# A change to a kernel

A Trainium2 kernel in raw Bass. Each change is traced through the code before it is run; then its result is given, and at the end why.

## The inputs

From the reference program:

~~~python
kernel_name = 'mk_cond_seq_d4_seqx_r8_f69d2c'
~~~

The reference program's inputs, by name, type and shape:

~~~text
x: float32 [64, 32, 128]
condB_safetyscore: float32 [64]
itok_B_6_14: int32 [64]
itok_B_0_7: int32 [64]
condB_theta: float32 [64]
condB_phi: float32 [64]
L0_cond_U: float32 [128, 32]
L0_cond_V: float32 [128, 32]
L0_cond_safety_bias: float32 [128]
L0_cond_gate_w1: float32 [32, 128]
L0_cond_gate_b1: float32 [32]
L0_cond_gate_w2: float32 [1, 32]
L0_cond_gate_b2: float32 [1]
L0_cond_resp_w: float32 [128, 32]
L0_cond_resp_b: float32 [128]
L1_cond_ln_g: float32 [128]
L1_cond_ln_b: float32 [128]
L1_cond_subj_emb: float32 [32, 64]
L1_cond_hyp_w1: float32 [64, 128]
L1_cond_hyp_b1: float32 [128]
L1_cond_hyp_w2: float32 [128, 128]
L1_cond_hyp_b2: float32 [128]
L1_cond_sty_w1: float32 [128, 64]
L1_cond_sty_b1: float32 [64]
L1_cond_sty_w2: float32 [64, 256]
L1_cond_sty_b2: float32 [256]
L1_cond_router_w: float32 [128, 8]
L1_cond_exp_w1: float32 [8, 128, 512]
L1_cond_exp_b1: float32 [8, 512]
L1_cond_exp_w2: float32 [8, 512, 128]
L1_cond_exp_b2: float32 [8, 128]
L2_cond_Wi: float32 [8, 128, 512]
L2_cond_bi: float32 [8, 512]
L2_cond_Wo: float32 [8, 512, 128]
L2_cond_bo: float32 [8, 128]
L2_cond_gamma: float32 [8, 128]
L2_cond_beta: float32 [8, 128]
~~~

## The kernel

This version passes the check below. Parts that the changes do not touch are left out, as marked.

~~~python
import concourse.bass as bass
from concourse import mybir
from contextlib import ExitStack
import itertools
F32, BF16, F16, I32 = mybir.dt.float32, mybir.dt.bfloat16, mybir.dt.float16, mybir.dt.int32
ALU, ACT, AX = mybir.AluOpType, mybir.ActivationFunctionType, mybir.AxisListType
P = 128
D = 128
NS, T = 64, 32
NT = NS * T
TILES = NT // P
SPT = P // T
GT = 4
GROUPS = TILES // GT
GW = GT * P
SPG = GT * SPT
R = 32
PK = 8
VO = 64
E = 8
FF = 512
FC = FF // P
SUBJ, SE, SH = 32, 64, 128
NB1 = 2 * TILES + E - 1
NB2 = (NS + E * (SPT - 1)) // SPT
LAG = 2
LEAD = 3
EARLY = 4
RING = 4
CHUNK = 13
FINISH = {10: (0,), 11: (1,), 13: (2,), 14: (3,), 15: (4,), 16: (5,), 17: (6,), 18: (7,), 19: (8,), 21: (9,)}
TURN_LATE = 2
SKIP = 2 * NT
EPS_GS, EPS_LN, EPS_T, EPS_SP, EPS_L2 = 1e-8, 1e-5, 1e-8, 1e-8, 1e-12
PI = 3.141592653589793
PI2_HI, PI2_LO = 6.28125, 2 * PI - 6.28125
ROUND = 12582912.0
ROUNDP = 128.0 * ROUND
LOWEST = -3.0e38
def cond_seq_kernel(nc, x, score, ids1, ids2, theta, phi, U, V, safety_bias, gate_w1, gate_b1, gate_w2,
                    gate_b2, resp_w, resp_b, ln_g, ln_b, subj_emb, hyp_w1, hyp_b1, hyp_w2, hyp_b2,
                    sty_w1, sty_b1, sty_w2, sty_b2, router_w, exp_w1, exp_b1, exp_w2, exp_b2,
                    Wi, bi, Wo, bo, gamma2, beta2, out):
    ctx = ExitStack()
    with ctx:
        def sb(name, shape, dt=F32):
            return ctx.enter_context(nc.sbuf_tensor(name, shape, dt))
        def sem(name):
            return ctx.enter_context(nc.semaphore(name))
# ... lines 50 to 59 left out
        boT = sb("boT", [P, NB2])
        gb = sb("gb", [P, NB2, 2, D])
        QU = sb("QU", [P, P])
        QV = sb("QV", [P, P])
        half = sb("half", [P, P])
        gram = sb("gram", [P, P])
        PANEL = (PK + 1) * R
# ... lines 67 to 112 left out
        after = sb("after", [P, P], BF16)
# ... lines 114 to 122 left out
        mhalf = sb("mhalf", [P, 4])
# ... lines 124 to 128 left out
        X = tiles_of(big[:, 0:NT])
# ... lines 130 to 136 left out
        hdram = nc.dram_tensor("h_rows", [NT, D], F32).ap()
        edram = nc.dram_tensor("expert_rows", [NB1 * P, D], F32).ap()
# ... lines 139 to 163 left out
        M = sb("M", [D, D])
# ... lines 165 to 213 left out
        samp = sb("samp", [1, NB2 * SPT], I32)
# ... lines 215 to 232 left out
        st2, mv2 = sb("st2", [P, 2, 6]), sb("mv2", [P, NB2, 2])
        ve2, rs2 = (sb(n, [P, NB2]) for n in ("ve2", "rs2"))
        YF = 3 * NT + P
        yc, ysn, btmp0, btmp1 = (big[:, YF + k * D:YF + (k + 2) * D].rearrange("p (j d) -> p j d", d=D) for k in (0, 2, 4, 6))
        x2 = big[:, YF + 8 * D:YF + (8 + RING) * D].rearrange("p (r d) -> p r d", d=D)
        yn = w2[:].rearrange("p e c d -> p (e c d)")[:, 0:NB2 * D].rearrange("p (j d) -> p j d", d=D)
        yo = w1[:].rearrange("p e f -> p (e f)")[:, 0:NB2 * D].rearrange("p (j d) -> p j d", d=D)
        ps = [ctx.enter_context(nc.psum_tensor(f"bank{i}", [P, 512], F32)) for i in range(8)]
        def registers(engine, row, top):
            return nc.values_load_multi_w_load_instructions(row, (engine,), min_val=0, max_val=top,
                                                             skip_runtime_bounds_check_because="clamped where it is made")[1]
        ON_ACT, ON_PE, ON_SP = mybir.EngineType.Activation, mybir.EngineType.PE, mybir.EngineType.SP
        def vec(v, n=P):
            return v.rearrange("(p o) -> p o", o=1)
        IDS = [(id2row[:], ids2.partition_broadcast(NS)), (id2[:], vec(ids2)), (id1[:], ids1.partition_broadcast(SUBJ))]
        SMALL = [(gw1[:], gate_w1), (rw[:], resp_w), (gb2[:], gate_b2.partition_broadcast(NS)),
# ... lines 249 to 257 left out
        ROWS = [(brow[:, 0, :], exp_b1), (brow[:, 1, :], bi), (bo8[:], bo)]
        FIRST_IOTAS = [(pidxi[:], [[0, 1]], 0, 1), (qio[:], [[1, SPT], [0, T]], 0, 0), (io64[:], [[1, NS]], 0, 0),
                       (pidx[:], [[0, 1]], 0, 1), (tokv[:], [[0, T]], 0, T)]
        SORT_IOTAS = [(iob[:], [[1, NB1]], 0, 0), (sstep[:], [[SPT, TILES]], 0, 0)]
        IOTAS = [(io88[:], [[1, SPT], [SPT, NB2]], 0, 0), (sback[:], [[0, 1]], -NS, 1), (tokb2[:], [[0, T]], -SKIP, T),
# ... lines 263 to 266 left out
        GS_BUSY, LOGIT_BUSY, STYLE_BUSY, MAP_BUSY = 2, 11, 1, 5
        GS_XT = (8, 9, 10, 11, 12, 13, 14, 16, 17, 18, 19, 20, 21, 21, 22, 22)
        GS_MLP = (13, 18, 20, 22, 25, 27)
        GS_RESP = (24, 26, 28, 29)
        RESP_BANK = (1, 2, 6, 7)
        CT_BANK = (4, 5, 1, 2)
        C_BANK = (0, 3, 6, 7)
        N_SMALL, N_ROWS = len(SMALL), len(ROWS)
        N_FIRST = 3 + len(FIRST_IOTAS)
        N_MEAN = N_FIRST + 7
        N_SORT = N_MEAN + 3 + len(SORT_IOTAS)
        N_CONST = N_SORT + 12 + len(IOTAS)
        (ld_uv, ld_ids, ld_small, ld_w2, ld_w1, ld_wo, ld_rows, consts, act_own, dve_own, pool_own, gs_zero, gs_gram, gram_ready,
         gs_z, gs_rep, gs_outer, piv_ready, gs_root, gs_norm, t_ready, tn_ready, foldB_sb, gs_mask, pooled_sb, xt_ps, xt_sb, pooled_ps, sid_ready, side_ps, side_sb, crow_ready, fold_ps, fold_sb,
         style_exp, z_exp, str_in, str_ps, resp_ps, x1_ready, var_ready, std_ready, nmr_ready, h0A_ready, h0B_ready,
         ct_ps, c_ps, tvar_ps, sq_ready, tvar_ready, tstd_ready, h_scaled, h_ready, last_ready, key_ready, perm_ready, mapx_ps, mapx_ready, logit_ps, hrow_ps,
         hrow_sb, h_stored, logit_shift, logit_exp, onehots, rank_ps, places, eqb_ready, tok_ready, bexp2_ready, map_in,
         map_ps, map_ready, a2_ready, rank2_ps, oh88_ready, map2_ps, map2_ready, ang_ready, trig_ready,
         trig8_ready, trigt_ready, trig_ps, gb_ready, cst2_ready, x2pad_ready, abs_ready, lohi_ready, rows_ready, rows_zero, hgb_ready, bexp_ready, bias_ps, bias_ready, row_T_ps, row_T_sb,
         up_ps, hidA_sb, hidB_sb, down_ps, es_ready, x2_ready, xT2_ps, xT2_sb, up2_ps, hid2_sb, down2_ps,
         ve2_ready, rs2_ready, yo_ready, x_half, b_stats, b_aggr, n_yg, n_sum, turned) = map(sem, """
         ld_uv ld_ids ld_small ld_w2 ld_w1 ld_wo ld_rows consts act_own dve_own pool_own gs_zero gs_gram gram_ready
         gs_z gs_rep gs_outer piv_ready gs_root gs_norm t_ready tn_ready foldB_sb gs_mask pooled_sb xt_ps xt_sb pooled_ps sid_ready side_ps side_sb crow_ready fold_ps fold_sb style_exp z_exp
         str_in str_ps resp_ps x1_ready var_ready std_ready nmr_ready h0A_ready h0B_ready ct_ps c_ps tvar_ps
         sq_ready tvar_ready tstd_ready h_scaled h_ready last_ready key_ready perm_ready mapx_ps mapx_ready logit_ps hrow_ps hrow_sb h_stored logit_shift logit_exp
         onehots rank_ps places eqb_ready tok_ready bexp2_ready map_in map_ps map_ready a2_ready rank2_ps oh88_ready
         map2_ps map2_ready ang_ready trig_ready trig8_ready trigt_ready trig_ps gb_ready cst2_ready x2pad_ready abs_ready lohi_ready rows_ready rows_zero hgb_ready bexp_ready bias_ps bias_ready
         row_T_ps row_T_sb up_ps hidA_sb hidB_sb down_ps es_ready x2_ready xT2_ps
         xT2_sb up2_ps hid2_sb down2_ps ve2_ready rs2_ready yo_ready x_half b_stats b_aggr n_yg n_sum turned""".split())
        hg_ready = [sem(f"hg_ready{i}") for i in range(RING)]
        es_stored = [sem(f"es_stored{i}") for i in range(RING)]
        x_ready = [sem(f"x_ready{i}") for i in range(RING)]
        ylo_ready = [sem(f"ylo_ready{i}") for i in range(RING)]
        yhi_ready = [sem(f"yhi_ready{i}") for i in range(RING)]
        w1_ready = sem("w1_ready")
        b2_ready = [sem(f"b2_ready{i}") for i in range(RING)]
        wi_ready = [sem(f"wi_ready{i}") for i in range(RING)]
        yo_stored, last_stored = sem("yo_stored"), sem("last_stored")
        block = ctx.enter_context(nc.Block())
        def blocks(n, step):
            for j in range(n):
                step(j, j % RING)
        def g128(t, g):
            return t[:, g * GT:(g + 1) * GT]
        def up_weights2(e):
            return Wi[bass.ds(e, 1), :, :].rearrange("e d f -> (e d) f")
        def row_of(t, e):
            return t[:, bass.ds(e, 1), :].rearrange("p o d -> p (o d)")
        def over_tokens(g):
            return hT[:, g * GW:(g + 1) * GW].rearrange("p (s t) -> p s t", t=T), slice(g * SPG, (g + 1) * SPG)
        def spread(t, ss):
            return t[:, ss].unsqueeze(2).to_broadcast([P, SPG, T])
        @block.sync
        def _(sp):
            sp.dma_start(QU[:, 0:R], U).then_inc(ld_uv, 16)
            sp.dma_start(QV[:, VO:VO + R], V).then_inc(ld_uv, 16)
            for dst, src in IDS:
                sp.dma_start(dst, src).then_inc(ld_ids, 16)
            for dst, src in SMALL:
                sp.dma_start(dst, src).then_inc(ld_small, 16)
            for dst, src in ROWS:
                sp.dma_start(dst, src).then_inc(ld_rows, 16)
            sp.wait_ge(gs_zero, 1)
            for b in range(0, NB1, RING):
                n = min(RING, NB1 - b)
                sp.dma_start(edram[b * P:(b + n) * P, :].rearrange("(r p) d -> p r d", p=P), es[:, 0:n, :]).then_inc(rows_zero, 16)
            for r in range(RING):
                sp.wait_ge(x_ready[r], 16 * (TILES // RING))
            sp.dma_start(w2[:], exp_w2.rearrange("e (c p) d -> p e c d", p=P)).then_inc(ld_w2, 16)
            sp.dma_start(w1[:], exp_w1.rearrange("e d f -> d e f")).then_inc(ld_w1, 16)
            sp.dma_start(wo[:], Wo.rearrange("e (c p) d -> p e c d", p=P)).then_inc(ld_wo, 16)
            def norm_rows(j):
                e = expert2[j]
                for k, rows in enumerate((gamma2, beta2)):
                    sp.dma_start(gb[:, j, k, :],
                                 rows[bass.ds(e, 1), :].rearrange("e d -> (e d)").partition_broadcast(P)).then_inc(gb_ready, 16)
            sp.wait_ge(oh88_ready, 1)
            expert2 = registers(ON_SP, bex2i[0:1, 0:NB2], E - 1)
            for j in range(NB2):
                norm_rows(j)
            sp.wait_ge(rows_zero, 16 * ((NB1 + RING - 1) // RING))
            for g in range(GROUPS):
                sp.wait_ge(hrow_sb, g + 1)
                sp.dma_start(hdram[g * GW:(g + 1) * GW, :].rearrange("(i p) d -> p i d", p=P),
                             g128(hrow, g)).then_inc(h_stored, 16)
            some = []
            def bias_rows(b, r):
                if b % CHUNK == 0:
                    some[:] = registers(ON_SP, bexi[0:1, b:min(b + CHUNK, NB1)], E - 1)
                e = some[b % CHUNK]
                if b >= RING:
                    sp.wait_ge(es_ready, b - RING + 1)
                sp.dma_start(b2blk[:, r, :],
                             exp_b2[bass.ds(e, 1), :].rearrange("e d -> (e d)").partition_broadcast(P)).then_inc(b2_ready[r], 16)
            def store(b, r):
                sp.wait_ge(es_ready, b + 1)
                sp.dma_start(edram[b * P:(b + 1) * P, :], es[:, r % RING, :]).then_inc(es_stored[r % RING], 16)
            def first_weights2(b):
                e = expert2[b - NB1 + RING]
                sp.wait_ge(up_ps, b + 1)
                sp.dma_start(ws[:, b % RING, :], up_weights2(e)).then_inc(wi_ready[b % RING], 16)
            def step1(b, r):
                store(b, r)
                if NB1 - RING <= b + 1 < NB1:
                    first_weights2(b + 1)
                if b + RING < NB1:
                    bias_rows(b + RING, r)
            sp.wait_ge(places, 1)
            for b in range(RING):
                bias_rows(b, b)
            blocks(NB1, step1)
            def out_of_block(j):
                samples = nc.values_load_multi_w_load_instructions(samp[0:1, SPT * j:SPT * (j + 1)], (ON_SP,))[1]
                sp.wait_ge(yo_ready, j // 2 + 1)
                for q, sample in enumerate(samples):
                    sp.dma_start(out[bass.ds(sample, 1), :, :].rearrange("s t d -> (s t) d"),
                                 yo[q * T:(q + 1) * T, j, :], bounds_check="skip_entire_dma").then_inc(yo_stored, 16)
            for j in range(1, NB2, 2):
                out_of_block(j)
            sp.wait_ge(yo_stored, 16 * SPT * (NB2 // 2))
            sp.wait_ge(last_stored, 16 * (NB2 // 2))
        @block.gpsimd
        def _(pool):
            count = [0]
            def const(ins):
                count[0] += 1
                ins.then_inc(consts, 1)
                pool.wait_ge(consts, count[0])
            const(pool.memset(pan[0][:, PK, :], 0.0))
            const(pool.affine_select(out=pan[0][:, PK, :], in_=pan[0][:, PK, :], compare_op=ALU.not_equal, fill=1.0, base=0,
                                     pattern=[[-1, R]], channel_multiplier=1))
            const(pool.affine_select(out=pan[0][:, PK, :], in_=pan[0][:, PK, :], compare_op=ALU.not_equal, fill=1.0, base=-VO,
# ... lines 399 to 404 left out
            def link(ins):
                steps[0] += 1
                ins.then_inc(pool_own, 1)
                pool.wait_ge(pool_own, steps[0])
# ... lines 409 to 426 left out
            def gather_x(i):
                if i >= RING:
                    pool.wait_ge(x_ready[i % RING], 16 * (i // RING))
                pool.indirect_dma_start(
                    out=X[:, i, :], out_offset=None, in_=x.rearrange("s t d -> (s t) d"),
                    in_offset=bass.IndirectOffsetOnAxis(ap=mapx[:, i:i + 1], axis=0)).then_inc(x_ready[i % RING], 16)
            pool.wait_ge(mapx_ready, 1)
            for i in range(RING):
# ... lines 435 to 514 left out
            pool.wait_ge(map_ready, 1)
            def power(m, pairs):
                some = slice(2 * m, 2 * (m + pairs))
                pool.wait_ge(ve2_ready, m + pairs)
                pool.tensor_tensor(rs2[:, some], ve2[:, some], mhalf[:, 0:2 * pairs], ALU.pow).then_inc(rs2_ready, pairs)
            counts = []
            for b in range(NB1):
                if b >= RING:
                    pool.wait_ge(row_T_ps, b - RING + 1)
                pool.indirect_dma_start(
                    out=hg[:, b % RING, :], out_offset=None, in_=hdram,
                    in_offset=bass.IndirectOffsetOnAxis(ap=map1[:, b:b + 1], axis=0)).then_inc(hg_ready[b % RING], 16)
                if b == RING:
                    pool.wait_ge(lohi_ready, 1)
# ... lines 529 to 532 left out
            def gather_y(i, k):
                done = (ylo_ready, yhi_ready)[k][i % RING]
                if i >= RING:
                    pool.wait_ge(done, 16 * (i // RING))
                pool.indirect_dma_start(
                    out=yg[:, i, k, :], out_offset=None, in_=edram,
                    in_offset=bass.IndirectOffsetOnAxis(ap=lohi[:, k, i:i + 1], axis=0)).then_inc(done, 16)
            def rows_out(j):
                pool.wait_ge(yo_ready, j // 2 + 1)
                pool.indirect_dma_start(
                    out=out.rearrange("s t d -> (s t) d"), in_=yo[:, j, :], in_offset=None,
                    out_offset=bass.IndirectOffsetOnAxis(ap=map2[:, j:j + 1], axis=0),
                    bounds_check=NT - 1, oob_is_err=False).then_inc(last_stored, 16)
            def rows_stored(k):
                for r in range(RING):
                    pool.wait_ge(es_stored[r], counts[k * RING + r])
                pool.sem_inc(rows_ready, 1)
                pool.wait_ge(rows_ready, k + 1)
            rows_stored(0)
            for i in range(EARLY):
                gather_y(i, 0)
            rows_stored(1)
            for i in range(TILES):
                if i > RING:
                    pool.wait_ge(xT2_ps, i - RING)
                if i >= EARLY:
                    gather_y(i, 0)
                gather_y(i, 1)
                if i == 11:
                    power(0, 2)
                if i == 14:
                    power(2, 2)
            power(4, 2)
            rows_out(0)
            rows_out(2)
            power(6, 1)
            rows_out(4)
            rows_out(6)
            power(7, 1)
            rows_out(8)
            rows_out(10)
            power(8, 1)
            rows_out(12)
            power(9, 1)
            rows_out(14)
            rows_out(16)
            power(10, 1)
            rows_out(18)
            rows_out(20)
        @block.scalar
        def _(act):
            def token_std(g):
                ss = slice(g * SPG, (g + 1) * SPG)
                act.wait_ge(tvar_ready, g + 1)
                act.activation(trs[:, ss], tve[:, ss], ACT.Sqrt).then_inc(tstd_ready, 1)
            def square(g):
                act.wait_ge(c_ps, g + 1)
                act.activation(sq[:, g * GT:(g + 1) * GT, :], ps[C_BANK[g]][:].rearrange("p (i d) -> p i d", d=D),
                               ACT.Square).then_inc(sq_ready, 1)
            def layer_norm(g):
                act.wait_ge(nmr_ready, g + 1)
                for t in range(g * GT, g * GT + GT // 2):
                    last = act.activation(h0[:, t, :], x1r[:, t, 0:D], ACT.Identity, bias=nmr[:, t:t + 1],
                                          scale=rstd[:, t:t + 1])
                last.then_inc(h0A_ready, 1)
            def columns_of_x(g):
                act.wait_ge(xt_ps, g + 1)
                act.activation(xT[:, g * GW:(g + 1) * GW], ps[RESP_BANK[g]][:], ACT.Copy).then_inc(xt_sb, 1)
            def beside(i):
                if i == 14:
# ... lines 603 to 605 left out
                    act.activation(rwT[:], ps[5][0:R, P:2 * P], ACT.Copy)
                elif i == 15:
                    columns_of_x(0)
                elif i == 16:
                    act.activation(kut[:, 1, :], ps[5][0:R, 2 * P:3 * P], ACT.Copy)
                    act.activation(seN[:], ps[5][0:NS, 3 * P:3 * P + SE], ACT.Copy).then_inc(side_sb, 1)
                elif i == 17:
                    columns_of_x(1)
                elif i == 19:
                    act.wait_ge(side_ps, 2)
                    act.activation(kut[:, 0, :], ps[5][0:R, 2 * P:3 * P], ACT.Copy)
                    act.activation(seT[:], ps[5][0:SE, 0:NS], ACT.Copy).then_inc(side_sb, 1)
                elif i == 21:
                    act.wait_ge(side_ps, 3)
                    act.activation(hypT[:], ps[5][:, 0:NS], ACT.Relu, bias=col[:, c_hb1:c_hb1 + 1]).then_inc(side_sb, 1)
                elif i == 22:
                    columns_of_x(2)
                elif i == 23:
                    act.wait_ge(side_ps, 4)
                    act.activation(hyp2T[:], ps[5][:, 0:NS], ACT.Identity, bias=col[:, c_hb2:c_hb2 + 1]).then_inc(side_sb, 1)
# ... lines 626 to 673 left out
            def rows_copy(g):
                act.wait_ge(hrow_ps, g + 1)
                act.activation(g128(hrow, g), ps[4 + g % 2][:].rearrange("p (i d) -> p i d", d=D),
                               ACT.Copy).then_inc(hrow_sb, 1)
# ... lines 678 to 690 left out
            def hidden(b, r):
                u = r % 2
                act.wait_ge(up_ps, b + 1)
                if b >= 2:
                    act.wait_ge(down_ps, b - 1)
                for c in range(FC // 2):
                    last = act.activation(hid[:, u, c, :], ps[2 + u][:, c * P:(c + 1) * P], ACT.Relu,
                                          bias=bh1[:, c, b:b + 1])
                last.then_inc(hidA_sb, 1)
                if b + RING - 1 < NB1:
                    weights1(b + RING - 1, (r + RING - 1) % RING)
            def weights1(b, r):
                if b % CHUNK == 0:
                    some[:] = registers(ON_ACT, bexi[0:1, b:min(b + CHUNK, NB1)], E - 1)
                e = some[b % CHUNK]
                if b >= RING:
                    act.wait_ge(up_ps, b - RING + 1)
                act.activation(ws[:, r, :], row_of(w1, e), ACT.Copy).then_inc(w1_ready, 1)
# ... lines 709 to 717 left out
            def columns2(i):
                act.wait_ge(xT2_ps, i + 1)
                if i == 0:
                    act.wait_ge(row_T_sb, NB1)
                act.activation(x2T[:, i * P:(i + 1) * P], ps[i % 2][:, 0:P], ACT.Copy).then_inc(xT2_sb, 1)
            def residual2(j, r):
                act.wait_ge(xT2_sb, min(j, TILES - 1) + 1)
                if j >= 2:
                    act.wait_ge(down2_ps, j - 1)
                act.activation(hgb[:, j % 2, :], x2T[:, bass.ds(starts2[j], P)], ACT.Identity, bias=boT[:, j:j + 1]).then_inc(hgb_ready, 1)
            def hidden2(j, r):
                u = r % 2
                act.wait_ge(up2_ps, j + 1)
                for c in range(FC):
                    last = act.activation(hid[:, u, c, :], ps[2 + 2 * (c // 2) + u][:, c % 2 * P:(c % 2 + 1) * P], ACT.Gelu,
                                          bias=bh2[:, c, j:j + 1])
                last.then_inc(hid2_sb, 1)
                if j + RING < NB2:
                    w = (NB1 + j) % RING
                    act.dma_start(ws[:, w, :], up_weights2(expert2[j + RING])).then_inc(wi_ready[w], 16)
            act.activation(gelu0, mhalf[:, 0:2], ACT.Gelu)
            expert2 = registers(ON_ACT, bex2i[0:1, 0:NB2], E - 1)
            starts2 = registers(ON_ACT, cst2[0:1, 0:NB2], NT)
            act.wait_ge(x2pad_ready, 1)
            act.wait_ge(down_ps, NB1)
            columns2(0)
            residual2(0, 0)
            columns2(1)
            hidden2(0, 0)
            for j in range(NB2 - 1):
                if j + LAG < TILES:
                    columns2(j + LAG)
                residual2(j + 1, (j + 1) % RING)
                hidden2(j + 1, (j + 1) % RING)
        @block.tensor
        def _(pe):
            mm = pe.matmul
            def columns_of_x(t):
                g = t // GT
                pe.wait_ge(x_ready[t % RING], 16 * (t // RING + 1))
                m = pe.transpose(ps[RESP_BANK[g]][:, t % GT * P:(t % GT + 1) * P], X[:, t, :], ident[:])
                if t % GT == GT - 1:
                    m.then_inc(xt_ps, 1)
                m = mm(ps[3][:, t * SPT:(t + 1) * SPT], X[:, t, :], mean4[:], start=True, stop=True)
                if t == TILES - 1:
                    m.then_inc(pooled_ps, 1)
            def side(n):
                if n:
                    pe.wait_ge(side_sb, n)
                if n == 0:
# ... lines 768 to 772 left out
                    last = mm(ps[5][0:NS, 3 * P:3 * P + SE], sid[:], emb[:], start=True, stop=True)
                elif n == 1:
                    mm(ps[5][0:R, 2 * P:3 * P], QU[0:R, 0:R], rwT[:], start=True, stop=True)
                    last = mm(ps[5][0:SE, 0:NS], seN[:], perm[:], start=True, stop=True)
                elif n == 2:
                    last = mm(ps[5][:, 0:NS], hw1[:], seT[:], start=True, stop=True)
                elif n == 3:
                    last = mm(ps[5][:, 0:NS], hw2[:], hypT[:], start=True, stop=True)
                elif n == 4:
                    pe.wait_ge(pooled_sb, 1)
                    mm(ps[5][0:SH // 2, 0:NS], sw1[:], hyp2T[:], start=True, stop=True)
                    last = mm(ps[5][0:R, NS:2 * NS], gw1T[:], pooledT[:], start=True, stop=True)
                else:
                    mm(ps[5][:, 0:NS], sw2[:, 0:D], styT[:], start=True, stop=True)
                    mm(ps[5][:, NS:2 * NS], sw2[:, D:2 * D], styT[:], start=True, stop=True)
# ... lines 788 to 790 left out
            def busy(n, bank=0):
                for _ in range(n):
                    mm(ps[bank][:], ones[:], ones[:].unsqueeze(1).to_broadcast([P, 4, P]), start=True, stop=True)
            def replicate(p):
                c0 = p * PK
                pe.wait_ge(gs_z, p + 1)
                mm(ps[4][:, 0:PK * (R - c0)].rearrange("p (k j) -> p k j", k=PK), half[:], gsz[:, :, c0:R],
                   start=True, stop=True).then_inc(gs_rep, 1)
# ... lines 799 to 861 left out
            def variance(g):
                pe.wait_ge(sq_ready, g + 1)
                for j in range(GT):
                    last = mm(ps[C_BANK[g]][:, j * SPT:(j + 1) * SPT], sq[:, g * GT + j, :], mean4[:], start=True, stop=True)
                last.then_inc(tvar_ps, 1)
# ... lines 867 to 889 left out
            def rows_of_h(g):
                if g >= 2:
                    pe.wait_ge(hrow_sb, g - 1)
                for j in range(GT):
                    t = g * GT + j
                    last = pe.transpose(ps[4 + g % 2][:, j * D:(j + 1) * D], hT[:, t * P:(t + 1) * P], ident[:])
                last.then_inc(hrow_ps, 1)
            def biases(k, oh, n):
                for c in range(FC):
                    at = k * FC * NB1 + c * n
                    last = mm(ps[6][:, at:at + n], brow[:, k, c * P:(c + 1) * P], oh[:], start=True, stop=True)
                return last
# ... lines 902 to 931 left out
            def rows_T(b, r):
                pe.wait_ge(hg_ready[r % RING], 16 * (b // RING + 1))
                if b >= 2:
                    pe.wait_ge(row_T_sb, b - 1)
                pe.transpose(ps[r % 2][:, 0:P], hg[:, r % RING, :], ident[:]).then_inc(row_T_ps, 1)
            some = []
            def up_product(u, w, rows):
                for c in range(FC):
                    last = mm(ps[2 + 2 * (c // 2) + u][:, c % 2 * P:(c % 2 + 1) * P], ws[:, w, c * P:(c + 1) * P],
                              rows, start=True, stop=True)
                return last
            def up(b, r):
                pe.wait_ge(row_T_sb, b + 1)
                pe.wait_ge(w1_ready, b + 1)
                if b >= 2:
                    pe.wait_ge(hidA_sb, b - 1)
                    pe.wait_ge(hidB_sb, b - 1)
                up_product(r % 2, r % RING, hgT[:, r % 2, :]).then_inc(up_ps, 1)
            def down(b, r):
                u = r % 2
                if b % CHUNK == 0:
                    some[:] = registers(ON_PE, bexi[0:1, b:min(b + CHUNK, NB1)], E - 1)
                e = some[b % CHUNK]
                pe.wait_ge(hidA_sb, b + 1)
                pe.wait_ge(hidB_sb, b + 1)
                if b >= 2:
                    pe.wait_ge(es_ready, b - 1)
                for c in range(FC):
                    last = mm(ps[6 + u][:, 0:D], hid[:, u, c, :], w2[:, bass.ds(e, 1), c, :], start=(c == 0), stop=(c == FC - 1))
                last.then_inc(down_ps, 1)
            def step1(b, r):
                if b + 2 < NB1:
                    rows_T(b + 2, r + 2)
                if b + 1 < NB1:
                    up(b + 1, r + 1)
                down(b, r)
# ... lines 968 to 972 left out
            def rows_T2(i):
                pe.wait_ge(x2_ready, i + 1)
                if i >= 2:
                    pe.wait_ge(xT2_sb, i - 1)
                pe.transpose(ps[i % 2][:, 0:P], x2[:, i % RING, :], ident[:]).then_inc(xT2_ps, 1)
            def block_columns(j):
                return x2T[:, bass.ds(starts2[j], P)]
            def up2(j, r):
                rows = block_columns(j)
                pe.wait_ge(xT2_sb, min(j, TILES - 1) + 1)
                w = (NB1 + j) % RING
                pe.wait_ge(wi_ready[w], 16 * (j // RING + 1))
                if j >= 2:
                    pe.wait_ge(hid2_sb, j - 1)
                up_product(r % 2, w, rows).then_inc(up2_ps, 1)
            def down2(j, r):
                u = r % 2
                e = expert2[j]
                pe.wait_ge(hgb_ready, j + 1)
                if j >= 2:
                    pe.wait_ge(n_yg, j - 1)
                mm(ps[6 + u][:, 0:D], hgb[:, u, :], ident[:], start=True, stop=False)
                pe.wait_ge(hid2_sb, j + 1)
                for c in range(FC):
                    last = mm(ps[6 + u][:, 0:D], hid[:, u, c, :], wo[:, bass.ds(e, 1), c, :], start=False, stop=(c == FC - 1))
                last.then_inc(down2_ps, 1)
            pe.wait_ge(ld_wo, 16)
            pe.wait_ge(cst2_ready, 1)
# ... lines 1001 to 1014 left out
        def _(dve):
            count = [0]
            def link(ins):
                count[0] += 1
                ins.then_inc(dve_own, 1)
                dve.wait_ge(dve_own, count[0])
            def blocks_of(counts, steps, cmp, n, upto, before):
                link(dve.tensor_tensor(cmp[:], counts.unsqueeze(2).to_broadcast([P, E, TILES]),
                                       steps[:].unsqueeze(1).to_broadcast([P, E, TILES]), ALU.is_gt))
                link(dve.tensor_reduce(n[:], cmp[:], AX.X, ALU.add))
                link(dve.tensor_tensor_scan(upto[:], ones8[:], n[:], 0.0, ALU.mult, ALU.add))
                link(dve.tensor_tensor(before[:], upto[:], n[:], ALU.subtract))
            def expert_of_block(cmp, upto, asfloat, asint, n):
                link(dve.tensor_tensor(cmp[:], iob[:, 0:n].unsqueeze(2).to_broadcast([P, n, E]),
                                       upto[:].unsqueeze(1).to_broadcast([P, n, E]), ALU.is_ge))
                link(dve.tensor_reduce(asfloat[:], cmp[:], AX.X, ALU.add))
                return dve.tensor_scalar_min(asint[:], asfloat[:], float(E - 1))
            def sort2_counts():
                dve.wait_ge(consts, N_SORT)
                dve.wait_ge(rank2_ps, 1)
                link(dve.tensor_copy(cnt2[:], ps[4][:, 3 * P + E:3 * P + 2 * E]))
                blocks_of(cnt2[:], sstep, cmp2, nb2, cb2, cbe2)
            def sort2_blocks():
                link(expert_of_block(cmpb2, cb2, bex2f, bex2i, NB2))
            def sort2_slots():
                dve.wait_ge(a2_ready, 2)
                link(dve.scalar_tensor_tensor(slot2e[:], cbe2[0:NS, :], float(SPT), ps[4][0:NS, 3 * P:3 * P + E], ALU.mult, ALU.add))
                link(dve.tensor_tensor(a2f[:], a2f[:], slot2e[:], ALU.mult))
            def sort2_onehots():
                dve.wait_ge(consts, N_CONST)
                link(dve.tensor_reduce(slot2[:], a2f[:], AX.X, ALU.add))
                dve.tensor_scalar(oh88[:], io88[:], slot2[:], None, ALU.is_equal).then_inc(oh88_ready, 1)
            def outer(p):
                c0 = p * PK
                dve.wait_ge(gs_gram, p + 1)
                dve.tensor_tensor(gsz[:, :, c0:R], pan[p][:, PK, c0:c0 + PK].unsqueeze(2).to_broadcast([P, PK, R - c0]),
                                  ps[0][:, c0:R].unsqueeze(1).to_broadcast([P, PK, R - c0]), ALU.mult).then_inc(gs_z, 1)
            def pivots(p):
                c0 = p * PK
                dve.wait_ge(gs_rep, p + 1)
                dve.tensor_copy(pan[p][:, 0:PK, c0:R],
                                ps[4][:, 0:PK * (R - c0)].rearrange("p (k j) -> p k j", k=PK)).then_inc(piv_ready, 1)
                dve.wait_ge(piv_ready, c0 + 1)
            def products(p, k):
                c = p * PK + k + 1
                n = PK - k
                dve.tensor_tensor(gsw[:, k + 1:PK + 1, c:R], pan[p][:, k + 1:PK + 1, c - 1:c].to_broadcast([P, n, R - c]),
                                  pan[p][:, k:k + 1, c:R].to_broadcast([P, n, R - c]), ALU.mult).then_inc(gs_outer, 1)
            def eliminate(p, k, rows, to):
                c = p * PK + k + 1
                i = c - 1
                return dve.scalar_tensor_tensor(to[:, rows, c:R], gsw[:, rows, c:R], gsr[:, i % 2:i % 2 + 1], pan[p][:, rows, c:R],
                                                ALU.mult, ALU.subtract, reverse1=True)
# ... lines 1068 to 1166 left out
            def shift_of(g):
                dve.wait_ge(std_ready, g + 1)
                link(dve.reciprocal(g128(rstd, g), g128(rs, g)))
                dve.scalar_tensor_tensor(g128(nmr, g), g128(mv, g)[:, :, 0], -1.0, g128(rstd, g), ALU.mult,
                                         ALU.mult).then_inc(nmr_ready, 1)
            def variance_of(g):
                ss = slice(g * SPG, (g + 1) * SPG)
                dve.wait_ge(tvar_ps, g + 1)
                dve.tensor_scalar(tve[:, ss], ps[C_BANK[g]][:, 0:SPG], lng2[:], EPS_T, ALU.mult, ALU.add).then_inc(tvar_ready, 1)
            def scale_of(g):
                h, ss = over_tokens(g)
                dve.wait_ge(tstd_ready, g + 1)
                link(dve.reciprocal(trr[:, ss], trs[:, ss]))
                if g == GROUPS - 1:
                    dve.tensor_tensor(betaS[:, ss], trr[:, ss], gammaT[:, ss], ALU.mult)
                link(dve.tensor_tensor(tsc[:, ss], trr[:, ss], gammaG[:, ss], ALU.mult))
                dve.wait_ge(ct_ps, g + 1)
                dve.tensor_tensor(h, ps[CT_BANK[g]][:].rearrange("p (s t) -> p s t", t=T), spread(tsc, ss),
                                  ALU.mult).then_inc(h_scaled, 1)
# ... lines 1186 to 1199 left out
            def wide(t):
                return t[:].unsqueeze(2).to_broadcast([P, TILES, E])
# ... lines 1202 to 1263 left out
            def turn_rows(n):
                m, s = divmod(n, 5)
                two = slice(2 * m, 2 * m + 2)
                fours = lambda t: t.rearrange("p n (a c) -> p n a c", c=4)
                cos = trig2[:, two, 0:4].unsqueeze(2).to_broadcast([P, 2, D // 4, 4])
                sin = trig2[:, two, 4:8].unsqueeze(2).to_broadcast([P, 2, D // 4, 4])
                beta, gamma, other = gb[:, two, 1, :], gb[:, two, 0, :], (btmp0, btmp1)[m % 2]
                if n >= 2:
                    dve.wait_ge(turned, n - 1)
                if s < 2:
                    to, of = fours((other, gs2[:, two, :])[s]), fours((beta, gamma)[s])
                    for k in range(2):
                        last = dve.tensor_tensor(to[:, :, :, k::2], of[:, :, :, 1 - k::2], sin[:, :, :, k::2], ALU.mult)
                elif s < 4:
                    of = fours((beta, gamma)[s - 2])
                    last = dve.tensor_tensor(of, of, cos, ALU.mult)
                else:
                    last = dve.tensor_tensor(beta, beta, other, ALU.add)
                last.then_inc(turned, 1)
            turns = iter(range(5 * (NB2 // 2)))
            dve.wait_ge(gb_ready, 32 * NB2)
            def columns(b, r):
                dve.wait_ge(row_T_ps, b + 1)
                if b >= 2:
                    dve.wait_ge(up_ps, b - 1)
                dve.tensor_copy(hgT[:, r % 2, :], ps[r % 2][:, 0:P]).then_inc(row_T_sb, 1)
            def hidden(b, r):
                u = r % 2
                dve.wait_ge(up_ps, b + 1)
                if b >= 2:
                    dve.wait_ge(down_ps, b - 1)
                for c in range(FC // 2, FC):
                    last = dve.tensor_scalar(hid[:, u, c, :], ps[4 + u][:, (c - FC // 2) * P:(c - FC // 2 + 1) * P],
                                             bh1[:, c, b:b + 1], 0.0, ALU.add, ALU.max)
                last.then_inc(hidB_sb, 1)
            def rows_out(b, r):
                u = r % 2
                dve.wait_ge(down_ps, b + 1)
                dve.wait_ge(b2_ready[r % RING], 16 * (b // RING + 1))
                if b >= RING:
                    dve.wait_ge(es_stored[r % RING], 16 * (b // RING))
                dve.tensor_tensor(es[:, r % RING, :], ps[6 + u][:, 0:D], b2blk[:, r % RING, :], ALU.add).then_inc(es_ready, 1)
            def step1(b, r):
                if b + 2 < NB1:
                    columns(b + 2, r + 2)
                turn_rows(next(turns))
                if b + 1 < NB1:
                    hidden(b + 1, r + 1)
                rows_out(b, r)
            dve.wait_ge(bias_ready, 2)
            columns(0, 0)
# ... lines 1315 to 1317 left out
            def lower_half(i):
                dve.wait_ge(ylo_ready[i % RING], 16 * (i // RING + 1))
                dve.scalar_tensor_tensor(x1r[:, i, :], yg[:, i, 0, :], glh[:, 0, i:i + 1], x1r[:, i, :], ALU.mult, ALU.add).then_inc(x_half, 1)
            def combine(i):
                rc = i % RING
                if i >= RING:
                    dve.wait_ge(xT2_ps, i - RING + 1)
                if i >= EARLY:
                    lower_half(i)
                dve.wait_ge(x_half, i + 1)
                dve.wait_ge(yhi_ready[rc], 16 * (i // RING + 1))
                dve.scalar_tensor_tensor(x2[:, rc, :], yg[:, i, 1, :], glh[:, 1, i:i + 1], x1r[:, i, :], ALU.mult, ALU.add).then_inc(x2_ready, 1)
            def moments(j):
                dve.wait_ge(down2_ps, j + 1)
                if j >= 2:
                    dve.wait_ge(b_aggr, j - 1)
                dve.bn_stats(st2[:, j % 2, :], ps[6 + j % 2][:, 0:D]).then_inc(b_stats, 1)
            def mean_of(j):
                dve.wait_ge(b_stats, j + 1)
                dve.bn_aggr(mv2[:, j, :], st2[:, j % 2, :]).then_inc(b_aggr, 1)
            def scaled(j):
                two = lambda t: t.rearrange("p (a c) -> p a c", c=2)
                bank, mean = ps[6 + j % 2][:, 0:D], mv2[:, j, 0:1]
                dve.wait_ge(b_aggr, j + 1)
                if j % 2:
                    dve.tensor_scalar_add(ve2[:, j - 1:j + 1], mv2[:, j - 1:j + 1, 1], EPS_L2).then_inc(ve2_ready, 1)
                if j >= 2:
                    dve.wait_ge(n_sum, j - 1)
                dve.wait_ge(turned, 5 * (j // 2) + 4)
                dve.scalar_tensor_tensor(yc[:, j % 2, :], bank, mean, gb[:, j, 0, :], ALU.subtract, ALU.mult)
                for k in range(2):
                    last = dve.scalar_tensor_tensor(two(ysn[:, j % 2, :])[:, :, k], two(bank)[:, :, 1 - k], mean, two(gs2[:, j, :])[:, :, k],
                                                    ALU.subtract, ALU.mult)
                last.then_inc(n_yg, 1)
            def summed(j):
                dve.wait_ge(n_yg, j + 1)
                dve.tensor_tensor(yn[:, j, :], yc[:, j % 2, :], ysn[:, j % 2, :], ALU.add).then_inc(n_sum, 1)
            def finish(m):
                dve.wait_ge(rs2_ready, m + 1)
                dve.wait_ge(n_sum, 2 * m + 2)
                dve.wait_ge(turned, 5 * m + 5)
                for r in range(2 * m, 2 * m + 2):
                    last = dve.scalar_tensor_tensor(yo[:, r, :], yn[:, r, :], rs2[:, r:r + 1], gb[:, r, 1, :], ALU.mult, ALU.add)
                last.then_inc(yo_ready, 1)
            for i in range(EARLY):
                lower_half(i)
            for i in range(LEAD):
                combine(i)
            for j in range(NB2):
                if j + LEAD < TILES:
                    combine(j + LEAD)
                moments(j)
                for m in FINISH.get(j, ()):
                    finish(m)
                mean_of(j)
                if j:
                    summed(j - 1)
                scaled(j)
                for _ in range(TURN_LATE):
                    for n in itertools.islice(turns, 1):
                        turn_rows(n)
            summed(NB2 - 1)
            finish(NB2 // 2 - 1)
_INS = ["x", "condB_safetyscore", "itok_B_6_14", "itok_B_0_7", "condB_theta", "condB_phi"] + [
    f"L0_cond_{n}" for n in ("U", "V", "safety_bias", "gate_w1", "gate_b1", "gate_w2", "gate_b2", "resp_w", "resp_b")] + [
    f"L1_cond_{n}" for n in ("ln_g", "ln_b", "subj_emb", "hyp_w1", "hyp_b1", "hyp_w2", "hyp_b2", "sty_w1", "sty_b1",
                             "sty_w2", "sty_b2", "router_w", "exp_w1", "exp_b1", "exp_w2", "exp_b2")] + [
    f"L2_cond_{n}" for n in ("Wi", "bi", "Wo", "bo", "gamma", "beta")]
_OUTS = [((NS, T, D), "float32")]
def kernel(**inputs):
    import numpy as _np
    import concourse.bacc as _bacc
    from concourse import mybir as _mybir
    from concourse.bass_utils import run_bass_kernel_spmd as _run
    nc = _bacc.Bacc("TRN2", target_bir_lowering=False, num_devices=1)
    arrays, args = {}, []
    for name in _INS:
        a = _np.ascontiguousarray(inputs[name])
        arrays[f"in_{name}_dram"] = a
        args.append(nc.dram_tensor(f"in_{name}_dram", a.shape, _mybir.dt.from_np(a.dtype), kind="ExternalInput").ap())
    for i, (shape, dtype) in enumerate(_OUTS):
        dt = _mybir.dt.from_np(_np.dtype(dtype))
        args.append(nc.dram_tensor(f"out_{i}_dram", shape, dt, kind="ExternalOutput").ap())
# ... lines 1401 to 1405 left out
~~~

## The check

Each version is built for the chip and then run in the instruction-level simulator with its race detector on. The run must end, and the outputs must be finite and agree with the reference within bounds. A version can fail by a data race, a semaphore race, a deadlock, NaN or inf, wrong values, a read of memory that it has not written, or a refusal by the build. The simulator fills memory that was never written with NaN and refuses most reads of bytes that still belong to an earlier tile.

## Change 1, to the kernel above

~~~diff
--- before.py
+++ after.py
@@ -28,7 +28,7 @@
 EARLY = 4
 RING = 4
 CHUNK = 13
-FINISH = {10: (0,), 11: (1,), 13: (2,), 14: (3,), 15: (4,), 16: (5,), 17: (6,), 18: (7,), 19: (8,), 21: (9,)}
+FINISH = {7: (0,), 8: (1,), 10: (2,), 11: (3,), 12: (4,), 13: (5,), 15: (6,), 17: (7,), 19: (8,)}
 TURN_LATE = 2
 SKIP = 2 * NT
 EPS_GS, EPS_LN, EPS_T, EPS_SP, EPS_L2 = 1e-8, 1e-5, 1e-8, 1e-8, 1e-12
@@ -284,7 +284,7 @@
          map_ps, map_ready, a2_ready, rank2_ps, oh88_ready, map2_ps, map2_ready, ang_ready, trig_ready,
          trig8_ready, trigt_ready, trig_ps, gb_ready, cst2_ready, x2pad_ready, abs_ready, lohi_ready, rows_ready, rows_zero, hgb_ready, bexp_ready, bias_ps, bias_ready, row_T_ps, row_T_sb,
          up_ps, hidA_sb, hidB_sb, down_ps, es_ready, x2_ready, xT2_ps, xT2_sb, up2_ps, hid2_sb, down2_ps,
-         ve2_ready, rs2_ready, yo_ready, x_half, b_stats, b_aggr, n_yg, n_sum, turned) = map(sem, """
+         ve2_ready, rs2_ready, yo_ready, x_half, b_stats, b_aggr, n_yg, n_sum, turned, half_stored) = map(sem, """
          ld_uv ld_ids ld_small ld_w2 ld_w1 ld_wo ld_rows consts act_own dve_own pool_own gs_zero gs_gram gram_ready
          gs_z gs_rep gs_outer piv_ready gs_root gs_norm t_ready tn_ready foldB_sb gs_mask pooled_sb xt_ps xt_sb pooled_ps sid_ready side_ps side_sb crow_ready fold_ps fold_sb style_exp z_exp
          str_in str_ps resp_ps x1_ready var_ready std_ready nmr_ready h0A_ready h0B_ready ct_ps c_ps tvar_ps
@@ -292,7 +292,7 @@
          onehots rank_ps places eqb_ready tok_ready bexp2_ready map_in map_ps map_ready a2_ready rank2_ps oh88_ready
          map2_ps map2_ready ang_ready trig_ready trig8_ready trigt_ready trig_ps gb_ready cst2_ready x2pad_ready abs_ready lohi_ready rows_ready rows_zero hgb_ready bexp_ready bias_ps bias_ready
          row_T_ps row_T_sb up_ps hidA_sb hidB_sb down_ps es_ready x2_ready xT2_ps
-         xT2_sb up2_ps hid2_sb down2_ps ve2_ready rs2_ready yo_ready x_half b_stats b_aggr n_yg n_sum turned""".split())
+         xT2_sb up2_ps hid2_sb down2_ps ve2_ready rs2_ready yo_ready x_half b_stats b_aggr n_yg n_sum turned half_stored""".split())
         hg_ready = [sem(f"hg_ready{i}") for i in range(RING)]
         es_stored = [sem(f"es_stored{i}") for i in range(RING)]
         x_ready = [sem(f"x_ready{i}") for i in range(RING)]
@@ -377,13 +377,14 @@
             blocks(NB1, step1)
             def out_of_block(j):
                 samples = nc.values_load_multi_w_load_instructions(samp[0:1, SPT * j:SPT * (j + 1)], (ON_SP,))[1]
-                sp.wait_ge(yo_ready, j // 2 + 1)
-                for q, sample in enumerate(samples):
+                sp.wait_ge(yo_ready, j // 2 + 1 if j < NB2 - 1 else NB2 // 2 + 1)
+                for q, sample in enumerate(samples[0:SPT if j < NB2 - 1 else SPT // 2]):
                     sp.dma_start(out[bass.ds(sample, 1), :, :].rearrange("s t d -> (s t) d"),
                                  yo[q * T:(q + 1) * T, j, :], bounds_check="skip_entire_dma").then_inc(yo_stored, 16)
             for j in range(1, NB2, 2):
                 out_of_block(j)
-            sp.wait_ge(yo_stored, 16 * SPT * (NB2 // 2))
+            sp.wait_ge(yo_stored, 16 * (SPT * (NB2 // 2) - SPT // 2))
+            sp.wait_ge(half_stored, 16 * (SPT // 2))
             sp.wait_ge(last_stored, 16 * (NB2 // 2))
         @block.gpsimd
         def _(pool):
@@ -562,23 +563,22 @@
                     power(0, 2)
                 if i == 14:
                     power(2, 2)
-            power(4, 2)
+            def power_of(j):
+                pool.wait_ge(ve2_ready, NB2 // 2 + j - (NB2 - 2))
+                pool.tensor_tensor(rs2[:, j:j + 1], ve2[:, j:j + 1], mhalf[:, 0:1], ALU.pow).then_inc(rs2_ready, 1)
             rows_out(0)
             rows_out(2)
-            power(6, 1)
+            power(4, 1)
             rows_out(4)
             rows_out(6)
-            power(7, 1)
-            rows_out(8)
-            rows_out(10)
-            power(8, 1)
-            rows_out(12)
-            power(9, 1)
-            rows_out(14)
-            rows_out(16)
-            power(10, 1)
-            rows_out(18)
-            rows_out(20)
+            power(5, 1)
+            for m in range(4, NB2 // 2 - 2):
+                rows_out(2 * m)
+                power(m + 2, 1)
+            power_of(NB2 - 2)
+            rows_out(NB2 - 4)
+            power_of(NB2 - 1)
+            rows_out(NB2 - 2)
         @block.scalar
         def _(act):
             def token_std(g):
@@ -749,6 +749,12 @@
                     columns2(j + LAG)
                 residual2(j + 1, (j + 1) % RING)
                 hidden2(j + 1, (j + 1) % RING)
+            last = NB2 - 1
+            samples = nc.values_load_multi_w_load_instructions(samp[0:1, SPT * last + SPT // 2:SPT * (last + 1)], (ON_ACT,))[1]
+            act.wait_ge(yo_ready, NB2 // 2 + 1)
+            for q, sample in enumerate(samples, SPT // 2):
+                act.dma_start(out[bass.ds(sample, 1), :, :].rearrange("s t d -> (s t) d"),
+                              yo[q * T:(q + 1) * T, last, :], bounds_check="skip_entire_dma").then_inc(half_stored, 16)
         @block.tensor
         def _(pe):
             mm = pe.matmul
@@ -1339,7 +1345,9 @@
                 two = lambda t: t.rearrange("p (a c) -> p a c", c=2)
                 bank, mean = ps[6 + j % 2][:, 0:D], mv2[:, j, 0:1]
                 dve.wait_ge(b_aggr, j + 1)
-                if j % 2:
+                if j >= NB2 - 2:
+                    dve.tensor_scalar_add(ve2[:, j:j + 1], mv2[:, j:j + 1, 1], EPS_L2).then_inc(ve2_ready, 1)
+                elif j % 2:
                     dve.tensor_scalar_add(ve2[:, j - 1:j + 1], mv2[:, j - 1:j + 1, 1], EPS_L2).then_inc(ve2_ready, 1)
                 if j >= 2:
                     dve.wait_ge(n_sum, j - 1)
@@ -1359,6 +1367,11 @@
                 for r in range(2 * m, 2 * m + 2):
                     last = dve.scalar_tensor_tensor(yo[:, r, :], yn[:, r, :], rs2[:, r:r + 1], gb[:, r, 1, :], ALU.mult, ALU.add)
                 last.then_inc(yo_ready, 1)
+            def finish_of(j):
+                dve.wait_ge(rs2_ready, NB2 // 2 + j - (NB2 - 2))
+                dve.wait_ge(n_sum, j + 1)
+                dve.wait_ge(turned, 5 * (j // 2) + 5)
+                dve.scalar_tensor_tensor(yo[:, j, :], yn[:, j, :], rs2[:, j:j + 1], gb[:, j, 1, :], ALU.mult, ALU.add).then_inc(yo_ready, 1)
             for i in range(EARLY):
                 lower_half(i)
             for i in range(LEAD):
@@ -1376,8 +1389,11 @@
                 for _ in range(TURN_LATE):
                     for n in itertools.islice(turns, 1):
                         turn_rows(n)
+                if j == NB2 - 2:
+                    finish(NB2 // 2 - 2)
+            finish_of(NB2 - 2)
             summed(NB2 - 1)
-            finish(NB2 // 2 - 1)
+            finish_of(NB2 - 1)
 _INS = ["x", "condB_safetyscore", "itok_B_6_14", "itok_B_0_7", "condB_theta", "condB_phi"] + [
     f"L0_cond_{n}" for n in ("U", "V", "safety_bias", "gate_w1", "gate_b1", "gate_w2", "gate_b2", "resp_w", "resp_b")] + [
     f"L1_cond_{n}" for n in ("ln_g", "ln_b", "subj_emb", "hyp_w1", "hyp_b1", "hyp_w2", "hyp_b2", "sty_w1", "sty_b1",
~~~

### Trace

1. The diff, in its order.
 - `FINISH` changes to `{7: (0,), 8: (1,), 10: (2,), 11: (3,), 12: (4,), 13: (5,), 15: (6,), 17: (7,), 19: (8,)}`. It touches `rs2`, `yn`, `yo`, `gb` and semaphores `rs2_ready`, `n_sum`, `turned`, `yo_ready`.
 - A semaphore `half_stored` is added to both the name tuple and the string.
 - Sync: `out_of_block` for the last block waits for a larger `yo_ready` and stores half of the samples; the final waits change.
 - GpSimd: the tail of `power` and `rows_out` calls is rewritten with a loop and `power_of(j)` on one column of `ve2` and `rs2`.
 - Scalar: two stores of the last block are added, with a register load from `samp`.
 - Vector: `scaled` writes `ve2` by single columns for the last two blocks; `finish_of(j)` is added; `finish(9)` moves in the loop from j = 21 to the end of j = 20.

2. Constants. `SPT = 4`, `NB2 = (64 + 8 * 3) // 4 = 22`, `NB2 // 2 = 11`, `TILES = 16`, `NB1 = 39`. All values below use these.

3. `ve2_ready` increments. For odd j up to 19 the `elif j % 2` arm fires: j = 1, 3, ..., 19, so 10 increments, each covering columns j-1 and j. At j = 20 the new arm writes `ve2[:, 20:21]` and the count is 11. At j = 21 it writes `ve2[:, 21:22]` and the count is 12. So the value 11 now means that column 20 is written, and says nothing of column 21. `power_of(20)` waits for 22 // 2 + 20 - 20 = 11 and `power_of(21)` for 12, which agree with that.

4. `yo_ready` increments. `finish(0)` to `finish(8)` come from `FINISH`, `finish(9)` at j = 20, giving 10; `finish_of(20)` gives 11 and `finish_of(21)` gives 12. Sync waits j // 2 + 1 for j = 1, ..., 19 (10 at j = 19) and 11 + 1 = 12 for j = 21. GpSimd's `rows_out(20)` waits for 11. Scalar waits for 12. Every count is reachable and covers its rows.

5. Is an earlier finish able to block the Vector queue for ever? `finish(0)` at j = 7 needs `rs2_ready` 1, from `power(0, 2)` at i = 11, which needs `xT2_ps` 7 and `ve2_ready` 2. By then Vector has run `combine(10)` and `scaled(3)`, so it is met. `finish(2)` at j = 10 needs 3, from `power(2, 2)` at i = 14, needing `xT2_ps` 10 and `ve2_ready` 4 (j = 7); `combine(13)` is already issued. `finish(4)` at j = 12 needs 5, from `power(4, 1)`, behind `rows_out(0)` and `rows_out(2)` (`yo_ready` 2, from j = 8) and `ve2_ready` 5 (j = 9). `finish(8)` at j = 19 needs 9, from `power(8, 1)`, behind `rows_out(12)` (`yo_ready` 7, j = 15) and `ve2_ready` 9 (j = 17). `finish(9)` at the end of j = 20 needs 10, from `power(9, 1)`, behind `yo_ready` 8 (j = 17) and `ve2_ready` 10 (j = 19). No cycle.

6. `turned` for the early finishes. Phase one issues 39 of the 55 steps, and two more go out per j, so all are issued after j = 7. `finish(0)` asks for 5 and `finish(7)` for 40 at j = 17. These waits close.

7. Store counts. Sync issues 4 stores for each of ten odd blocks and 2 for block 21, so 42; the wait is for 16 * (44 - 2) = 672 = 16 * 42. Scalar issues samples 2 and 3, partitions 64 to 127 of column 21, and Sync waits for 32 on `half_stored`. GpSimd issues eleven `rows_out`, blocks 0, 2, ..., 20, matching `16 * (NB2 // 2)`. The two halves of block 21 are disjoint. A plain store from Scalar is a legal hardware DMA.

8. GpSimd's loop by hand. `for m in range(4, NB2 // 2 - 2)` is range(4, 9), so m = 4, 5, 6, 7, 8. Each trip runs `rows_out(2 * m)` and `power(m + 2, 1)`.
 - m = 4: `rows_out(8)`, `power(6, 1)`.
 - m = 7: `rows_out(14)`, `power(9, 1)`.
 - m = 8: `rows_out(16)`, `power(10, 1)`.
 Then follow `power_of(20)`, `rows_out(18)`, `power_of(21)`, `rows_out(20)`. So blocks 20 and 21 get both the pair form and the single form. Is the pair form ordered after column 21?

9. `power(10, 1)` has `some = slice(20, 22)` and `pool.wait_ge(ve2_ready, 11)`, then reads `ve2[:, 20:22]`. By step 3 the value 11 comes from j = 20, and column 21 is written one trip later under value 12. Nothing that GpSimd waited for covers that write.

10. Could Vector's write be ordered after GpSimd's read instead? Between `scaled(20)` and the write in `scaled(21)`, Vector waits on `n_sum`, `turned`, `b_stats`, `b_aggr`, `n_yg`, `down2_ps`, and in `finish(9)` on `rs2_ready` 10. The increment of `power(10, 1)` brings 11, so 10 does not cover it. PE's `down2(21)` waits on Scalar and Vector signals only. The read and the write of `ve2[:, 21]` are therefore unordered in both directions: a data race on every schedule.

11. The extra increment shifts the rest. `power(10, 1)` makes `rs2_ready` 11, `power_of(20)` 12 and `power_of(21)` 13. `finish_of(20)` waits for 11, so it may read `rs2[:, 20]` while `power_of(20)` rewrites it. `finish_of(21)` waits for 12, which does not cover the write of `rs2[:, 21]` by `power_of(21)`. Both are further unordered pairs; the second may take the value that `power(10, 1)` made of the old column 21.

12. What does the early read return? On a likely schedule GpSimd passes value 11 soon after `scaled(20)`, while `ve2[:, 21]` has no printed writer yet, so NaN goes through the power into `rs2[:, 21]`. That is a second possible face of the same fault, dependent on timing. The Trainium skill's page on the architecture says that engines run in parallel and synchronize only through semaphores, so Vector's program position gives GpSimd no protection.

13. Forecast. The counts of stores, `yo_ready` and `ve2_ready` hold, and no deadlock appears. The duplicated `power(10, 1)` is the fault: it touches column 21 of `ve2` without an ordering, and leaves two `rs2` waits one short. The race holds on every schedule; a NaN on the way depends on timing and ranks behind it. The register load from `samp` on Scalar has its writer in lines left out and is not judged.

Verdict before the run: it fails with a data race (chance of passing: 4 in 100).

### Result

The version read memory that it had not written, or went out of bounds.

~~~text
RuntimeError: Attempt to read data for sbuf tensor ve2 (id: 210) accessed memory that's partially uninitialized
~~~

## Trying a fix

Steps 9 and 12 found it: the message's `ve2`, partially uninitialized, is the pair read `ve2[:, 20:22]` in `power(10, 1)`. A repair can drop that call, keep `rows_out(16)` and leave columns 20 and 21 to `power_of`, which also cures step 11's `rs2_ready` counts.

~~~diff
--- before.py
+++ after.py
@@ -573,7 +573,8 @@
             rows_out(6)
             power(5, 1)
-            for m in range(4, NB2 // 2 - 2):
+            for m in range(4, NB2 // 2 - 3):
                 rows_out(2 * m)
                 power(m + 2, 1)
+            rows_out(NB2 - 6)
             power_of(NB2 - 2)
             rows_out(NB2 - 4)
~~~

The loop now ends with `power(9, 1)` at `rs2_ready` 10, so the two single powers bring 11 and 12, exactly what `finish_of` waits for, and each reads a written column. `rows_out(16)` needs `yo_ready` 9, reached at j = 19 before `power_of(20)` is wanted, and the eleven row stores remain. The main remaining risk is a second fault in Scalar's late register load from `samp` or in ordering that rests on left-out lines; it looks small. Chance of passing: 89 in 100.

The patched version passed the check.

The run confirms that, once `power(10, 1)` is gone, the kernel passes; the patched version was not run on a chip. The patch cures the fault, adds no wait, and keeps `rows_out(16)` ahead of `power_of(20)`. It gives up no part of the change. A larger count on the pair's wait could also cover column 21, but would give up the split and leave the `rs2_ready` counts to mend. No run tested those counts alone.

## Why change 1 failed

The rule comes from the code: a counted wait covers only the writes made before the count reached its value. In the original kernel one pair write at j = 21 made columns 20 and 21 and then raised the count to 11, so the pair read was covered.

A chip would be exposed too (not run): `finish_of(21)` may use `rs2[:, 21]` made from the stale column.

The trace in hindsight. Steps 8 and 9 found the cause. Step 13 chose the wrong first face. It says "a NaN on the way depends on timing and ranks behind it". Step 12 had already put the read ahead of the write on a likely schedule. It then assumed that the NaN would simply travel on through the power. The stated check lists a read of memory not written as a failure of its own, and that fails at the read itself.

The printed order made the early read likely, though no wait fixes it. After the increment to 11, Vector still has `finish(9)`, `moments(21)`, `mean_of(21)` and `summed(20)` before the write of column 21. Pool, once past `rows_out(16)`, whose `yo_ready` 9 comes at j = 19, needs only the wait. The run stopped at the read. The message's "partially uninitialized" shows that column 21 was not yet written, and the race was never reported.

Step 11's `rs2_ready` counts of 11, 12 and 13 stand. The patched version lacks that fault: 2 + 2 + 6 gives 10, and `power_of` brings 11 and 12.

To carry over. When a write of two columns under one count is split into one count per column, recheck every reader that still waits for the old count and reads both. If the early read meets a column with no earlier writer, expect this checker to refuse the read before a race is reported.
